# A change to a kernel

A Trainium2 kernel in Tile. Each change is traced through the code before it is run; then its result is given, and at the end why.

## The inputs

From the reference program:

~~~python
kernel_name = 'mk_prb_d1_jaxref_r8_6bbae1'
~~~

The reference program's inputs, by name, type and shape:

~~~text
L0_attn_x: float32 [32, 256, 128]
L0_attn_Wq: float32 [128, 128]
L0_attn_Wk: float32 [128, 128]
L0_attn_Wv: float32 [128, 128]
L0_attn_Wo: float32 [128, 128]
L0_ffn_ln1_w: float32 [128]
L0_ffn_ln1_b: float32 [128]
L0_ffn_in_proj_w: float32 [384, 128]
L0_ffn_in_proj_b: float32 [384]
L0_ffn_out_proj_w: float32 [128, 128]
L0_ffn_out_proj_b: float32 [128]
L0_ffn_ln2_w: float32 [128]
L0_ffn_ln2_b: float32 [128]
L0_ffn_router_w: float32 [8, 128]
L0_ffn_w1: float32 [8, 128, 256]
L0_ffn_w2: float32 [8, 256, 128]
~~~

## The kernel

This version passes the check below.

~~~python
import math
from contextlib import ExitStack
import numpy as np
import concourse.bass as bass
import concourse.tile as tile
from concourse import mybir
from concourse._compat import with_exitstack
from concourse.ap import dram_disjoint_views
F32 = mybir.dt.float32
BF16 = mybir.dt.bfloat16
I32 = mybir.dt.int32
AF = mybir.ActivationFunctionType
ALU = mybir.AluOpType
AX = mybir.AxisListType
PSUM = bass.MemoryType.PSUM
P = 128
NB = 32
SEQ = 256
NH, HD = 16, 8
NE, FF = 8, 256
NCHUNK = 16
NTILE = 64
BLK = 256
NBLK = 2 * NTILE * P // BLK + NE - 1
EPS = 1e-5
NEG = -1.0e30
C_ID = 0
C_HALF = C_ID + P
C_M4 = C_HALF + 2
C_CAUSAL = C_M4 + 4
C_IOTA = C_CAUSAL + 32
C_TRI = C_IOTA + NE
C_ONES = C_TRI + P
C_BLK = C_ONES + P
C_BEFORE = C_BLK + NBLK
C_CEN = C_BEFORE + NE * NE
C_ALL = C_CEN + P
def constants():
    c = np.zeros((P, C_ALL), np.float32)
    c[:, C_ID:C_ID + P] = np.eye(P)
    for n in range(NH):
        g, m = n // 2 % 2, n // 4 * 2 + n % 2
        for d in range(HD):
            o = C_CEN + 64 * g + 8 * m + d
            c[8 * n:8 * n + 8, o] -= 1.0 / HD
            c[8 * n + d, o] += 1.0
    p = np.arange(P)
    c[p, C_HALF + (p // 16) % 2] = 1.0
    c[p, C_M4 + (p // 8) % 4] = 1.0
    c[:, C_CAUSAL:C_CAUSAL + 32] = np.where(np.arange(32)[None, :] <= (p % 32)[:, None], 0.0, NEG)
    c[:, C_IOTA:C_IOTA + NE] = np.arange(NE) - NE
    c[:, C_TRI:C_TRI + P] = p[:, None] < p[None, :]
    c[:, C_ONES:C_ONES + P] = 1.0
    c[:, C_BLK:C_BLK + NBLK] = BLK * np.arange(NBLK)
    e = np.arange(NE)
    c[:, C_BEFORE:C_BEFORE + NE * NE] = (e[None, :] < e[:, None]).reshape(1, -1)
    return c
@with_exitstack
def block_kernel(
    ctx: ExitStack,
    tc: tile.TileContext,
    x: bass.AP,
    Wq: bass.AP,
    Wk: bass.AP,
    Wv: bass.AP,
    Wo: bass.AP,
    ln1_w: bass.AP,
    ln1_b: bass.AP,
    in_proj_w: bass.AP,
    in_proj_b: bass.AP,
    out_proj_w: bass.AP,
    out_proj_b: bass.AP,
    ln2_w: bass.AP,
    ln2_b: bass.AP,
    router_w: bass.AP,
    w1: bass.AP,
    w2: bass.AP,
    consts: bass.AP,
    out: bass.AP,
):
    nc = tc.nc
    ctx.enter_context(nc.allow_non_contiguous_dma(reason="vectors over partitions"))
    xv = x.rearrange("s (i c k) e -> i c s (k e)", c=4, k=4)
    cp = ctx.enter_context(tc.tile_pool(name="cp", bufs=1))
    cst = cp.tile([P, C_CEN], F32, name="cst")
    nc.sync.dma_start(cst, consts[:, 0:C_CEN])
    ident = cst[:, C_ID:C_ID + P]
    half = cst[:, C_HALF:C_HALF + 2]
    iota = cst[:, C_IOTA:C_IOTA + NE]
    xnT = cp.tile([P, NCHUNK, 512], F32, name="xnT")
    zx = cp.tile([P, NTILE, P], F32, name="zx")
    lg = cp.tile([P, NTILE, NE], F32, name="lg")
    dp = ctx.enter_context(tc.tile_pool(name="dp", bufs=1, space=bass.MemoryType.DRAM))
    resd = dp.tile([NB, SEQ, P], F32, name="resd")
    xsd = dp.tile([NBLK * BLK, P], F32, name="xsd")
    ysd = dp.tile([NBLK * BLK, P], F32, name="ysd")
    vald = dp.tile([NCHUNK, P, 4, 16 * (HD + 1)], F32, name="vald")
    posd = dp.tile([NB, SEQ, 2], I32, name="posd")
    gated = dp.tile([NB, SEQ, 2], F32, name="gated")
    xsd_views = dram_disjoint_views(xsd, 2 * NTILE)
    rv = resd.rearrange("s (i c k) e -> i c s (k e)", c=4, k=4)
    vec = cp.tile([P, 7], F32, name="vec")
    for n, v in enumerate((ln1_w, ln1_b, ln2_w, ln2_b)):
        nc.gpsimd.dma_start(vec[:, n:n + 1], v.rearrange("(p o) -> p o", o=1))
    nc.gpsimd.dma_start(vec[:, 4:7], in_proj_b.rearrange("(t p) -> p t", p=P))
    l1w, l1b, l2w, l2b = (vec[:, n:n + 1] for n in range(4))
    bq, bk, bv = (vec[:, n:n + 1] for n in range(4, 7))
    bout = cp.tile([P, P], F32, name="bout")
    nc.gpsimd.dma_start(bout, out_proj_b.partition_broadcast(P))
    identb = cp.tile([P, P], BF16, name="identb")
    nc.vector.tensor_copy(identb, ident)
    causalb = cp.tile([P, 32], BF16, name="causalb")
    nc.vector.tensor_copy(causalb, cst[:, C_CAUSAL:C_CAUSAL + 32])
    bk4 = cp.tile([P, 4], F32, name="bk4")
    nc.vector.tensor_scalar(bk4, cst[:, C_M4:C_M4 + 4], bk, None, ALU.mult)
    mhalf = cp.tile([P, 4, 1], F32, name="mhalf")
    nc.vector.memset(mhalf, -0.5)
    wqkv = cp.tile([P, 3, P], F32, name="wqkv")
    wo = cp.tile([P, P], F32, name="wo")
    inT = cp.tile([P, 3, P], F32, name="inT")
    outT = cp.tile([P, P], F32, name="outT")
    rT = cp.tile([P, NE], F32, name="rT")
    bh = ctx.enter_context(tc.tile_pool(name="bh", bufs=2))
    axs = ExitStack()
    ax = axs.enter_context(tc.tile_pool(name="ax", bufs=7))
    def load(i):
        xt = ax.tile([P, 4, P], F32, tag="xt", name=f"xt{i}")
        for c in range(4):
            nc.sync.dma_start(xt[32 * c:32 * c + 32].rearrange("s k e -> s (k e)"), xv[i, c])
        return xt
    AHEAD = 3
    xts = {i: load(i) for i in range(AHEAD)}
    with tc.tile_pool(name="ld", bufs=1) as ld, tc.tile_pool(name="pld", bufs=2, space=PSUM) as pld:
        ipw = ld.tile([P, 3, P], F32, name="ipw")
        nc.scalar.dma_start(ipw, in_proj_w.rearrange("(t p) e -> p t e", p=P))
        opw = ld.tile([P, P], F32, name="opw")
        nc.scalar.dma_start(opw, out_proj_w)
        rw = ld.tile([NE, P], F32, name="rw")
        nc.scalar.dma_start(rw, router_w)
        ccen = ld.tile([P, P], F32, name="ccen")
        nc.scalar.dma_start(ccen, consts[:, C_CEN:C_ALL])
        qkw = ld.tile([P, 2, P], F32, name="qkw")
        nc.scalar.dma_start(qkw[:, 0, :], Wq)
        nc.scalar.dma_start(qkw[:, 1, :], Wk)
        nc.scalar.dma_start(wqkv[:, 2, :], Wv)
        nc.scalar.dma_start(wo, Wo)
        pt = pld.tile([P, 4, P], F32, tag="pt", name="pt0")
        for n in range(3):
            nc.tensor.transpose(pt[:, n, :], ipw[:, n, :], ident)
        nc.tensor.transpose(pt[:, 3, :], opw, ident)
        nc.vector.tensor_copy(inT[:, 0:2, :], pt[:, 0:2, :])
        nc.vector.tensor_copy(
            inT[:, 2, :].rearrange("p (j g d) -> p j g d", j=4, g=4),
            pt[:, 2, :].rearrange("p (g j d) -> p j g d", j=4, g=4),
        )
        nc.vector.tensor_copy(outT, pt[:, 3, :])
        bvs = ld.tile([P, P], F32, name="bvs")
        nc.vector.tensor_copy(bvs, bv.to_broadcast([P, P]))
        pbo = pld.tile([P, P], F32, tag="pt", name="pbo")
        nc.tensor.matmul(pbo, bvs, outT, start=True, stop=True)
        nc.vector.tensor_tensor(bout, bout, pbo, ALU.add)
        pt = pld.tile([P, 4, P], F32, tag="pt", name="pt1")
        nc.tensor.transpose(pt[:, 0, :], qkw[:, 0, :], ident)
        nc.tensor.transpose(pt[:, 1, :], qkw[:, 1, :], ident)
        nc.tensor.transpose(pt[:, 2, 0:NE], rw, ident[0:NE, 0:NE])
        qkT = ld.tile([P, 2, P], F32, name="qkT")
        nc.vector.tensor_copy(qkT, pt[:, 0:2, :])
        nc.vector.tensor_copy(rT, pt[:, 2, 0:NE])
        pw = pld.tile([P, 2, P], F32, tag="pt", name="pw")
        for n in range(2):
            nc.tensor.matmul(pw[:, n, :], qkT[:, n, :], ccen, start=True, stop=True)
        nc.vector.tensor_copy(wqkv[:, 0:2, :], pw)
    pu = ctx.enter_context(tc.tile_pool(name="pu", bufs=4, space=PSUM))
    pw = ctx.enter_context(tc.tile_pool(name="pw", bufs=4, space=PSUM))
    def bank_u(shape, name):
        return pu.tile(shape, F32, tag="u", name=name)
    def bank_w(shape, name):
        return pw.tile(shape, F32, tag="w", name=name)
    NV = 3
    vaugs = []
    for n in range(NV):
        va = bh.tile([P, 2, NH, 32], F32, tag=f"va{n}", name=f"va{n}", bufs=1)
        nc.gpsimd.memset(va, 0.0)
        for h in range(2):
            nc.gpsimd.memset(va.rearrange("p i (m h) d -> p (i m) h d", h=2)[:, :, h, 16 + h:17 + h], 1.0)
        vaugs.append(va)
    NQ = 2
    qkts = []
    for n in range(NQ):
        qk = bh.tile([P, 2, 2, 2, 8, 16], F32, tag=f"qk{n}", name=f"qk{n}", bufs=1)
        nc.gpsimd.memset(qk, 0.0)
        for ti in range(2):
            nc.gpsimd.memset(qk[:, ti, 1].rearrange("p g m r -> p (g m) r")[:, :, 9:10], 1.0)
        qkts.append(qk)
    mts = []
    for n in range(2):
        mt = bh.tile([P, 2, P], F32, tag=f"mt{n}", name=f"mt{n}", bufs=1)
        nc.gpsimd.memset(mt, 0.0)
        mts.append(mt)
    apools = ExitStack()
    a1 = apools.enter_context(tc.tile_pool(name="a1", bufs=1))
    a2 = apools.enter_context(tc.tile_pool(name="a2", bufs=2))
    vs, vbs = [], []
    for n in range(2):
        v = a1.tile([P, 4, 4, 4, HD + 1], F32, tag=f"v{n}", name=f"v{n}")
        nc.gpsimd.memset(v.rearrange("p j k g d -> p (j k g) d")[:, :, HD:HD + 1], 1.0)
        vs.append(v)
        vb = a1.tile([P, 4, 4, 16 * (HD + 1)], F32, tag=f"vb{n}", name=f"vb{n}")
        nc.gpsimd.memset(vb, 0.0)
        vbs.append(vb)
    NZ = 32
    zero = a1.tile([P, 1, NBLK * BLK // NZ], F32, tag="zero", name="zero")
    nc.gpsimd.memset(zero, 0.0)
    xsz = xsd.rearrange("(p r) w -> p (r w)", p=P).rearrange("p (n w) -> p n w", n=NZ)
    def clear(n):
        nc.sync.dma_start(xsz[:, 3 * n:min(3 * n + 3, NZ)], zero.to_broadcast([P, min(3, NZ - 3 * n), NBLK * BLK // NZ]))
    rss, nrm, mvs, zns, hTs, qTs, kbt, scs, prs, pTs, wps, os, oTs, x1s, h2s = ({} for _ in range(15))
    def stats(src, tag, i, bufs=2):
        st = a2.tile([P, 4, 6], F32, tag="st", name=f"st{tag}{i}")
        mv = a2.tile([P, 4, 2], F32, tag=f"mv{tag}", name=f"mv{tag}{i}")
        for k in range(4):
            nc.vector.bn_stats(st[:, k, :], src[:, k, :])
            nc.vector.bn_aggr(mv[:, k, :], st[:, k, :])
        rs = a2.tile([P, 4, 1], F32, tag=f"rs{tag}", name=f"rs{tag}{i}")
        nc.gpsimd.tensor_scalar(rs, mv[:, :, 1:2], EPS, None, ALU.add)
        nc.gpsimd.tensor_tensor(rs, rs, mhalf, ALU.pow)
        return mv, rs
    def measure(i):
        mv, rs = stats(xts[i], "a", i)
        nb = a2.tile([P, 4, 1], F32, tag="nb", name=f"nb{i}")
        nc.gpsimd.tensor_tensor(nb, mv[:, :, 0:1], rs, ALU.mult)
        nc.gpsimd.tensor_scalar(nb, nb, -1.0, None, ALU.mult)
        r2 = a2.tile([P, 4, 1], F32, tag="r2", name=f"r2{i}")
        nc.gpsimd.tensor_tensor(r2, rs, rs, ALU.mult)
        nc.gpsimd.tensor_tensor(r2, r2, mv[:, :, 1:2], ALU.mult)
        nc.gpsimd.tensor_scalar(r2, r2, EPS, None, ALU.add)
        nc.gpsimd.tensor_tensor(r2, r2, mhalf, ALU.pow)
        nrm[i] = rs, nb, r2
    def tokens(i):
        return zx[:, 4 * i:4 * i + 4]
    def norms(i):
        rs, nb, r2 = nrm.pop(i)
        for k in range(4):
            nc.scalar.activation(
                tokens(i)[:, k, :], xts[i][:, k, :], AF.Identity, bias=nb[:, k, :], scale=rs[:, k, :]
            )
        zns[i] = a2.tile([P, 4, P], F32, tag="zn", name=f"zn{i}")
        nc.gpsimd.tensor_tensor(zns[i], tokens(i), r2.to_broadcast([P, 4, P]), ALU.mult)
    def transposed(src, tag, i):
        pt = bank_u([P, 4, P], f"pt{tag}{i}")
        for k in range(4):
            nc.tensor.transpose(pt[:, k, :], src[:, k, :], ident)
        return pt.rearrange("p k t -> p (k t)")
    def turn_in(i):
        nc.scalar.copy(xnT[:, i, :], transposed(tokens(i), "a", i))
        hTs[i] = a2.tile([P, 512], F32, tag="hT", name=f"hT{i}")
        nc.scalar.activation(hTs[i], transposed(zns.pop(i), "b", i), AF.Identity, bias=l1b, scale=l1w)
        nc.gpsimd.tensor_tensor(tokens(i), tokens(i), bout.unsqueeze(1).to_broadcast([P, 4, P]), ALU.add)
    def project_in(i):
        hT = hTs.pop(i)
        pk = bank_u([P, 512], f"pk{i}")
        nc.tensor.matmul(pk, inT[:, 1, :], hT, start=True, stop=True)
        kb = kbt[i] = a2.tile([P, 4, 512], F32, tag="kb", name=f"kb{i}")
        for j in range(4):
            m = cst[:, C_M4 + j:C_M4 + j + 1]
            nc.scalar.activation(kb[:, j, :], pk, AF.Identity, bias=bk4[:, j:j + 1], scale=m)
        pq = bank_u([P, 512], f"pq{i}")
        nc.tensor.matmul(pq, inT[:, 0, :], hT, start=True, stop=True)
        qTs[i] = a2.tile([P, 512], F32, tag="qT", name=f"qT{i}")
        nc.scalar.activation(qTs[i], pq, AF.Identity, bias=bq, scale=1.0)
        pv = bank_u([P, 4, 4, 32], f"pv{i}")
        for k in range(4):
            nc.tensor.matmul(pv[:, :, k, :], hT[:, k * P:(k + 1) * P], inT[:, 2, :], start=True, stop=True)
        nc.scalar.copy(
            vs[i % 2].rearrange("p j k g d -> p (j k g) d")[:, :, 0:HD],
            pv.rearrange("p j k (g d) -> p (j k g) d", d=HD),
        )
        nc.sync.dma_start(vald[i], vs[i % 2].rearrange("p j k g d -> p j (k g d)"))
    def spread(i):
        for j in range(4):
            nc.sync.dma_start(
                vbs[i % 2][32 * j:32 * j + 32, j], vald[i].rearrange("(c t) j w -> j t c w", c=4)[j]
            )
    def scores(i):
        qT, kb = qTs.pop(i), kbt.pop(i)
        sc = scs[i] = [bank_w([P, 4, P], f"sc{i}_{g}") for g in range(4)]
        for g in range(4):
            nc.tensor.matmul(
                sc[g].rearrange("p k (j t) -> p (k j) t", t=32),
                identb,
                causalb.unsqueeze(1).to_broadcast([P, 16, 32]),
                start=True,
                stop=True,
            )
        for k in range(4):
            for g in range(4):
                r = 32 * g
                for c in range(4):
                    o = k * P + 32 * c
                    nc.tensor.matmul(
                        sc[g][32 * c:32 * c + 32, k, :],
                        qT[r:r + 32, o:o + 32],
                        kb[r:r + 32, :, o:o + 32],
                        start=False,
                        stop=True,
                        skip_group_check=True,
                    )
        prs[i] = [
            a2.tile([P, 2, 16, 32], F32, tag=f"pr{h}", name=f"pr{i}_{h}", bufs=1) for h in range(2)
        ]
    def lessened(i, g):
        s = scs[i][g].rearrange("p k (j t) -> p (k j) t", t=32)
        mx = a2.tile([P, 16, 1], F32, tag="mx", name=f"mx{i}_{g}")
        nc.vector.tensor_reduce(mx, s, AX.X, ALU.max)
        nc.vector.tensor_tensor(prs[i][g // 2][:, g % 2], s, mx.to_broadcast([P, 16, 32]), ALU.subtract)
    def exponents(i, h):
        nc.scalar.activation(prs[i][h], prs[i][h], AF.Exp, scale=1.0 / math.sqrt(HD))
    def turn_weights(i, g):
        pT = a2.tile([P, 512], F32, tag="pT", name=f"pT{i}_{g}", bufs=5)
        pr = prs[i][g // 2][:, g % 2].rearrange("p (k j) t -> p k (j t)", k=4)
        nc.scalar.copy(pT, transposed(pr, f"p{g}_", i))
        pTs[i, g] = pT
    def weigh(i):
        vb = vbs[i % 2].rearrange("p j c (k g d) -> p k c g j d", k=4, g=4)
        wps[i] = []
        for h in range(2):
            po = bank_u([P, 2, 4, 4, HD + 1], f"po{i}_{h}")
            wps[i].append(po)
            for k in range(2):
                for g in range(4):
                    for c in range(4):
                        o = (2 * h + k) * P + 32 * c
                        nc.tensor.matmul(
                            po[32 * c:32 * c + 32, k, g],
                            pTs[i, g][:, o:o + 32],
                            vb[:, 2 * h + k, c, g],
                            start=True,
                            stop=True,
                        )
        for g in range(4):
            del pTs[i, g]
    def divide(i):
        o = os[i] = a2.tile([P, 4, P], F32, tag="o", name=f"o{i}", bufs=1)
        ov = o.rearrange("p (h k) (a d) -> p h (k a) d", h=2, d=HD)
        for h, po in enumerate(wps.pop(i)):
            pf = po.rearrange("p k g j d -> p (k g j) d")
            den = a2.tile([P, 32, 1], F32, tag="den", name=f"aden{i}_{h}")
            nc.vector.reciprocal(den, pf[:, :, HD:HD + 1])
            nc.vector.tensor_tensor(ov[:, h], pf[:, :, 0:HD], den.to_broadcast([P, 32, HD]), ALU.mult)
    def turn_out(i):
        oTs[i] = a2.tile([P, 512], F32, tag="oT", name=f"oT{i}", bufs=1)
        nc.scalar.copy(oTs[i], transposed(os.pop(i), "o", i))
    def project_out(i):
        oT = oTs.pop(i)
        px = bank_u([P, 4, P], f"px{i}")
        for k in range(4):
            nc.tensor.matmul(px[:, k, :], oT[:, k * P:(k + 1) * P], outT, start=True, stop=True)
        x1 = x1s[i] = a2.tile([P, 4, P], F32, tag="x1", name=f"x1{i}")
        nc.vector.tensor_tensor(x1, px, tokens(i), ALU.add)
        mvs[i], rss[i] = stats(x1, "c", i)
        xt = xts.pop(i)
        nc.gpsimd.tensor_tensor(xt, xt, x1, ALU.add)
        for c in range(4):
            nc.sync.dma_start(rv[i, c], xt[32 * c:32 * c + 32].rearrange("s k e -> s (k e)"))
    def normalise(i):
        x1, mv, rs = x1s.pop(i), mvs.pop(i), rss.pop(i)
        for k in range(4):
            nc.gpsimd.tensor_scalar(
                tokens(i)[:, k, :], x1[:, k, :], mv[:, k, 0:1], rs[:, k, :], ALU.subtract, ALU.mult
            )
    def turn_normed(i):
        h2s[i] = a2.tile([P, 512], F32, tag="h2", name=f"h2{i}")
        nc.scalar.activation(h2s[i], transposed(tokens(i), "c", i), AF.Identity, bias=l2b, scale=l2w)
    def logits(i):
        pl = bank_u([P, 4, NE], f"pl{i}")
        h2 = h2s.pop(i)
        for k in range(4):
            nc.tensor.matmul(pl[:, k, :], h2[:, k * P:(k + 1) * P], rT, start=True, stop=True)
        nc.vector.tensor_copy(lg[:, 4 * i:4 * i + 4, :], pl)
    def chunk(i):
        return 0 <= i < NCHUNK
    def first_rounds():
        for i in range(-4, NCHUNK):
            if chunk(i + 5) and i + 5 >= AHEAD:
                xts[i + 5] = load(i + 5)
            if 0 <= i < (NZ + 2) // 3:
                clear(i)
            if chunk(i + 2):
                turn_in(i + 2)
            if chunk(i - 1):
                turn_out(i - 1)
            if chunk(i):
                lessened(i, 2)
                lessened(i, 3)
                turn_weights(i, 0)
                turn_weights(i, 1)
                exponents(i, 1)
            if chunk(i + 1):
                spread(i + 1)
            if chunk(i + 2):
                project_in(i + 2)
            if i == NCHUNK - 1:
                project(0, 0)
            if chunk(i - 1):
                project_out(i - 1)
            if chunk(i):
                turn_weights(i, 2)
                turn_weights(i, 3)
            if chunk(i + 3):
                norms(i + 3)
            if chunk(i + 4):
                measure(i + 4)
            if i == NCHUNK - 1:
                project(0, 1)
            if chunk(i - 1):
                normalise(i - 1)
            if chunk(i + 1):
                scores(i + 1)
            if chunk(i - 2):
                turn_normed(i - 2)
            if chunk(i + 1):
                lessened(i + 1, 0)
                lessened(i + 1, 1)
                exponents(i + 1, 0)
            if chunk(i):
                weigh(i)
            if i == NCHUNK - 1:
                turn_qk(0)
            if chunk(i):
                divide(i)
            if chunk(i - 2):
                logits(i - 2)
            if i == NCHUNK - 2:
                gather(0)
                gather(1)
    def last_rounds():
        n = NCHUNK - 1
        yield turn_out(n)
        yield turn_normed(n - 1)
        yield project_out(n)
        yield logits(n - 1)
        yield normalise(n)
        yield turn_normed(n)
        yield logits(n)
    xs_all = xnT.rearrange("p i (k c s) -> p i c k s", k=4, c=4)
    NU = 2 * NB
    xs, ot, qas, kas, exs, pos, oas, res = {}, {}, {}, {}, {}, {}, {}, {}
    def gather(s):
        xs[s] = bh.tile([P, SEQ], F32, tag="xs", name=f"xs{s}", bufs=2)
        nc.gpsimd.tensor_copy(xs[s].rearrange("p (i c k) -> p i c k", c=4, k=4), xs_all[:, :, :, :, s])
    def fetch_residual(s):
        res[s] = b2.tile([P, 2, P], F32, tag="res", name=f"res{s}", bufs=NB // 2 + 4)
        nc.sync.dma_start(res[s], resd[s].rearrange("(i t) e -> t i e", t=P))
    def project(s, ti):
        pp = bank_w([P, 3, P], f"pp{s}_{ti}")
        nc.tensor.matmul(
            pp.rearrange("p n m -> p (n m)"), xs[s][:, ti * P:(ti + 1) * P],
            wqkv.rearrange("p n m -> p (n m)"), start=True, stop=True,
        )
        sq = bh.tile([P, 32, HD], F32, tag="sq", name=f"sq{s}_{ti}", bufs=1)
        pqk = pp[:, 0:2].rearrange("p n (a d) -> p (n a) d", d=HD)
        nc.scalar.activation(sq, pqk, AF.Square, scale=1.0 / math.sqrt(HD - 1))
        qk = qkts[s % NQ][:, ti].rearrange("p n g m r -> p (n g m) r")
        nc.scalar.copy(qk[:, :, 0:HD], pqk)
        vo = vaugs[s % NV][:, ti].rearrange("p (m h) d -> p m h d", h=2)
        pi = pp[:, 2].rearrange("p (m h d) -> p m h d", h=2, d=HD)
        for h in range(2):
            nc.vector.tensor_copy(vo[:, :, h, 8 * h:8 * h + 8], pi[:, :, h])
        nc.vector.tensor_reduce(qk[:, :, HD:HD + 1], sq, AX.X, ALU.add)
    def turn_qk(u):
        s, g = divmod(u, 2)
        pp = bank_w([P, 2, 2, P], f"pqk{u}")
        for n in range(2):
            for ti in range(2):
                nc.tensor.transpose(
                    pp[:, n, ti, :], qkts[s % NQ][:, ti, n, g].rearrange("p m r -> p (m r)"), ident
                )
        pp = pp.rearrange("p n t m -> p n (t m)")
        qas[u] = qa = bh.tile([P, SEQ], F32, tag="qa", name=f"qa{u}", bufs=4)
        nc.scalar.copy(qa, pp[:, 0, :])
        kas[u] = ka = bh.tile([P, 2, SEQ], F32, tag="ka", name=f"ka{u}", bufs=4)
        nc.vector.tensor_scalar(ka[:, 0, :], pp[:, 1, :], half[:, 0:1], None, ALU.mult)
        nc.scalar.activation(ka[:, 1, :], pp[:, 1, :], AF.Identity, scale=half[:, 1:2])
    def scores_of(t):
        sm, sT = [], []
        for x in range(2):
            if 0 <= t + LEAD + x < 8 * NU:
                y = t + LEAD + x
                sm.append((y, bank_w([P, 2, SEQ], f"sm{y}")))
            if 0 <= t + x < 8 * NU:
                y = t + x
                sT.append((y, bank_u([P, 2, SEQ], f"sT{y}")))
        for i in range(2):
            for y, sc in sm:
                u, h, r = y // 8, y // 4 % 2, 32 * (y % 4)
                nc.tensor.matmul(
                    sc[:, i, :], qas[u][r:r + 32, i * P:(i + 1) * P], kas[u][r:r + 32, h, :],
                    start=True, stop=True,
                )
            for y, sc in sT:
                u, h, r = y // 8, y // 4 % 2, 32 * (y % 4)
                nc.tensor.matmul(
                    sc[:, i, :], kas[u][r:r + 32, h, i * P:(i + 1) * P], qas[u][r:r + 32, :],
                    start=True, stop=True,
                )
        for y, sc in sm:
            o = 32 * (y % 4) + 16 * (y // 4 % 2) + 9
            nc.vector.tensor_reduce(mts[y // 8 % 2][:, :, o:o + 1], sc, AX.X, ALU.max, negate=True)
        for y, sc in sT:
            exs[y] = b2.tile([P, 2, SEQ], F32, tag="ex", name=f"ex{y}", bufs=10)
            nc.scalar.activation(exs[y], sc, AF.Exp, scale=1.0 / HD)
    def lessen(u):
        pm_ = bank_w([P, 2, P], f"pm{u}")
        for si in range(2):
            nc.tensor.transpose(pm_[:, si, :], mts[u % 2][:, si, :], ident)
        nc.vector.tensor_tensor(qas[u], qas[u], pm_.rearrange("p i s -> p (i s)"), ALU.add)
    def weigh_head(u, h):
        s, g = divmod(u, 2)
        if h == 0:
            pos[u] = bank_u([P, SEQ], f"pav{u}")
        for ti in range(2):
            for j in range(4):
                nc.tensor.matmul(
                    pos[u][32 * j:32 * j + 32, :],
                    vaugs[s % NV][:, ti, 4 * j + 2 * g + h, :],
                    exs[8 * u + 4 * h + j][:, ti, :],
                    start=(h == 0 and ti == 0),
                    stop=(h == 1 and ti == 1),
                )
        if h == 1:
            oas[u] = b2.tile([P, SEQ], F32, tag="oa", name=f"oa{u}")
            nc.scalar.copy(oas[u], pos.pop(u))
    def divide_unit(u):
        s, g = divmod(u, 2)
        pt = bank_u([P, 2, P], f"pt{u}")
        oa = oas.pop(u)
        for si in range(2):
            nc.tensor.transpose(pt[:, si, :], oa[:, si * P:(si + 1) * P], ident)
        ptv = pt.rearrange("p i (j r) -> p (i j) r", r=32)
        den = b2.tile([P, 8, 2], F32, tag="den", name=f"den{u}")
        nc.vector.reciprocal(den, ptv[:, :, 16:18])
        if g == 0:
            ot[s] = b2.tile([P, 2, P], F32, tag="ot", name=f"ot{s}")
        nc.vector.tensor_tensor(
            ot[s].rearrange("p i (j g h d) -> p (i j) g h d", g=2, h=2, d=HD)[:, :, g],
            ptv[:, :, 0:16].rearrange("p a (h d) -> p a h d", d=HD),
            den.unsqueeze(3).to_broadcast([P, 8, 2, HD]),
            ALU.mult,
        )
    def turn(s):
        pt = bank_w([P, 2, P], f"po{s}")
        o = ot.pop(s)
        for si in range(2):
            nc.tensor.transpose(pt[:, si, :], o[:, si, :], ident)
        oT = b2.tile([P, SEQ], F32, tag="oT", name=f"boT{s}")
        nc.vector.tensor_copy(oT, pt.rearrange("p i s -> p (i s)"))
        return oT
    def close(s, oT):
        py = bank_w([P, 2, P], f"py{s}")
        for i in range(2):
            nc.tensor.matmul(py[:, i, :], oT[:, i * P:(i + 1) * P], wo, start=True, stop=True)
        nc.vector.tensor_tensor(res[s], res[s], py, ALU.add)
        part(s)
    gt = {}
    def r_tile(name, *shape, dt=F32):
        gt[name] = r1.tile([P, *shape], dt, tag=name, name=name)
        return gt[name]
    all8 = [P, NTILE, NE]
    io = iota.unsqueeze(1).to_broadcast(all8)
    def over8(ap):
        return ap.to_broadcast(all8)
    def first_max(src, m, oh):
        t = gt["t"]
        yield nc.vector.tensor_reduce(m, src, AX.X, ALU.max)
        yield nc.vector.tensor_tensor(t, src, over8(m), ALU.is_equal)
        yield nc.vector.tensor_tensor(t, t, io, ALU.mult)
        yield nc.vector.tensor_reduce(gt["m"], t, AX.X, ALU.min)
        yield nc.vector.tensor_tensor(oh, io, over8(gt["m"]), ALU.is_equal)
    def route():
        m = r_tile("m", NTILE, 1)
        t = r_tile("t", NTILE, NE)
        gates = r_tile("gates", NTILE, 2)
        oh1, oh2 = r_tile("oh1", NTILE, NE), r_tile("oh2", NTILE, NE)
        yield nc.vector.tensor_reduce(m, lg, AX.X, ALU.max)
        yield nc.vector.tensor_tensor(lg, lg, over8(m), ALU.subtract)
        yield nc.scalar.activation(lg, lg, AF.Exp)
        yield nc.vector.tensor_reduce(m, lg, AX.X, ALU.add)
        yield nc.vector.reciprocal(m, m)
        yield nc.vector.tensor_tensor(lg, lg, over8(m), ALU.mult)
        yield from first_max(lg, gates[:, :, 0:1], oh1)
        yield nc.vector.scalar_tensor_tensor(lg, oh1, -2.0, lg, ALU.mult, ALU.add)
        yield from first_max(lg, gates[:, :, 1:2], oh2)
        a, b = r_tile("cnt0", NTILE, NE), r_tile("cnt1", NTILE, NE)
        yield nc.vector.tensor_tensor(a, oh1, oh2, ALU.add)
        d = 1
        while d < NTILE:
            yield nc.vector.tensor_tensor(b[:, d:], a[:, d:], a[:, 0:NTILE - d], ALU.add)
            yield nc.gpsimd.tensor_copy(b[:, 0:d], a[:, 0:d])
            a, b = b, a
            d *= 2
        pc = bank_w([P, 2, NE], "pc")
        nc.tensor.matmul(pc[:, 0, :], cst[:, C_TRI:C_TRI + P], a[:, NTILE - 1, :], start=True, stop=True)
        nc.tensor.matmul(pc[:, 1, :], cst[:, C_ONES:C_ONES + P], a[:, NTILE - 1, :], start=True, stop=True)
        n8 = r_tile("n8", 2, NE)
        yield nc.vector.tensor_copy(n8, pc)
        cmp1 = r_tile("cmp1", NE, NBLK)
        blks = cst[:, C_BLK:C_BLK + NBLK]
        yield nc.vector.tensor_tensor(
            cmp1,
            n8[:, 1, :].unsqueeze(2).to_broadcast([P, NE, NBLK]),
            blks.unsqueeze(1).to_broadcast([P, NE, NBLK]),
            ALU.is_gt,
        )
        nb = r_tile("nb", NE, 1)
        yield nc.vector.tensor_reduce(nb, cmp1, AX.X, ALU.add)
        yield nc.vector.tensor_scalar(nb, nb, float(BLK), None, ALU.mult)
        cmp2 = r_tile("cmp2", NE, NE)
        before = cst[:, C_BEFORE:C_BEFORE + NE * NE].rearrange("p (a b) -> p a b", b=NE)
        yield nc.vector.tensor_tensor(
            cmp2, before, nb.rearrange("p e o -> p o e").to_broadcast([P, NE, NE]), ALU.mult
        )
        base = r_tile("base", NE, 1)
        yield nc.vector.tensor_reduce(base, cmp2, AX.X, ALU.add)
        yield nc.vector.tensor_tensor(nb, base, nb, ALU.add)
        yield nc.vector.tensor_tensor(
            cmp1.rearrange("p e n -> p (e n)").rearrange("p (n e) -> p n e", e=NE),
            blks.unsqueeze(2).to_broadcast([P, NBLK, NE]),
            nb.rearrange("p e o -> p o e").to_broadcast([P, NBLK, NE]),
            ALU.is_ge,
        )
        eb = r_tile("eb", NBLK, 1)
        yield nc.vector.tensor_reduce(
            eb, cmp1.rearrange("p e n -> p (e n)").rearrange("p (n e) -> p n e", e=NE), AX.X, ALU.add
        )
        ebi = r_tile("ebi", NBLK, 1, dt=I32)
        yield nc.vector.tensor_scalar(ebi, eb, float(NE - 1), None, ALU.min)
        yield nc.vector.tensor_tensor(
            n8[:, 0, :], n8[:, 0, :], base.rearrange("p e o -> p (e o)"), ALU.add
        )
        yield nc.vector.tensor_scalar(n8[:, 0, :], n8[:, 0, :], -1.0, None, ALU.add)
        yield nc.vector.tensor_tensor(a, a, n8[:, 0:1, :].to_broadcast(all8), ALU.add)
        posi = r_tile("posi", NTILE, 2, dt=I32)
        for n, oh in enumerate((oh1, oh2)):
            yield nc.vector.tensor_tensor(oh, oh, a, ALU.mult)
            yield nc.vector.tensor_reduce(m, oh, AX.X, ALU.add)
            yield nc.vector.tensor_copy(posi[:, :, n:n + 1], m)
        for name, dram, src, dt in (("posb", posd, posi, I32), ("gateb", gated, gates, F32)):
            dv = dram.rearrange("s (i c k) u -> c s i (k u)", c=4, k=4)
            for c in range(4):
                nc.sync.dma_start(dv[c], src[32 * c:32 * c + 32].rearrange("p (i k) u -> p i (k u)", k=4))
            dst = r_tile(name, NB, 2, 2, dt=dt)
            for ti in range(2):
                nc.sync.dma_start(dst[:, :, ti, :], dram[:, ti * P:(ti + 1) * P, :].rearrange("s t u -> t s u"))
        for n in range(2):
            for k in range(NTILE):
                yield nc.gpsimd.indirect_dma_start(
                    xsd_views[n * NTILE + k],
                    bass.IndirectOffsetOnAxis(ap=posi[:, k, n:n + 1], axis=0),
                    zx[:, k, :],
                    None,
                )
    xb, wb, hb, yb = {}, {}, {}, {}
    def fetch(n):
        xb[n] = c2.tile([P, 2, P], F32, tag="xb", name=f"xb{n}", bufs=5)
        nc.gpsimd.dma_start(xb[n], xsd[n * BLK:(n + 1) * BLK].rearrange("(p j) w -> p j w", j=2))
        e = nc.sync.value_load(gt["ebi"][0:1, n, :], min_val=0, max_val=NE - 1)
        w1b = c2.tile([P, FF], F32, tag="w1b", name=f"w1b{n}", bufs=5)
        w2b = c2.tile([P, 2, P], F32, tag="w2b", name=f"w2b{n}", bufs=5)
        nc.sync.dma_start(w1b, w1[bass.ds(e, 1)].rearrange("o p f -> p (o f)"))
        nc.sync.dma_start(w2b, w2[bass.ds(e, 1)].rearrange("o (f p) h -> p (o f) h", p=P))
        wb[n] = w1b, w2b
    def enter(n):
        px = bank_u([P, 2, P], f"px{n}")
        for j in range(2):
            nc.tensor.transpose(px[:, j, :], xb[n][:, j, :], ident)
        del xb[n]
        hb[n] = c2.tile([P, BLK], F32, tag="xT", name=f"xT{n}")
        nc.scalar.activation(
            hb[n], px.rearrange("p j t -> p (j t)"), AF.Identity, bias=l2b, scale=l2w
        )
    def hidden(n):
        ph = bank_w([P, 2, BLK], f"ph{n}")
        xT = hb.pop(n)
        for f in range(2):
            nc.tensor.matmul(ph[:, f, :], wb[n][0][:, f * P:(f + 1) * P], xT, start=True, stop=True)
        yb[n] = c2.tile([P, 2, BLK], F32, tag="ge", name=f"ge{n}")
        nc.scalar.activation(yb[n], ph, AF.Gelu)
    def leave(n):
        pe = bank_u([P, 2, P], f"pe{n}")
        ge, w2b = yb.pop(n), wb.pop(n)[1]
        for j in range(2):
            for f in range(2):
                nc.tensor.matmul(
                    pe[:, j, :], ge[:, f, j * P:(j + 1) * P], w2b[:, f, :], start=(f == 0), stop=(f == 1)
                )
        ye = c2.tile([P, 2, P], F32, tag="ye", name=f"ye{n}", bufs=3)
        nc.vector.tensor_copy(ye, pe)
        nc.gpsimd.dma_start(ysd[n * BLK:(n + 1) * BLK].rearrange("(p j) h -> p j h", j=2), ye)
    def experts():
        for n in range(4):
            fetch(n)
        for n in range(-2, NBLK):
            if n >= 0 and n + 4 < NBLK:
                fetch(n + 4)
            if n + 2 < NBLK:
                enter(n + 2)
            if 0 <= n + 1 < NBLK:
                hidden(n + 1)
            if n >= 0:
                leave(n)
    yg = {}
    left = {s: 2 for s in range(NB)}
    def part(s):
        left[s] -= 1
        if left[s] == 0:
            nc.sync.dma_start(out[s].rearrange("(i t) e -> t i e", t=P), res.pop(s))
    def combine():
        for s in range(NB + BEHIND):
            if s < NB:
                yg[s] = b2.tile([P, 2, 2, P], F32, tag="yg", name=f"yg{s}", bufs=BEHIND + 1)
                for ti in range(2):
                    for n in range(2):
                        yield nc.gpsimd.indirect_dma_start(
                            yg[s][:, ti, n, :],
                            None,
                            ysd,
                            bass.IndirectOffsetOnAxis(ap=gt["posb"][:, s, ti, n:n + 1], axis=0),
                        )
            if s >= BEHIND:
                z = s - BEHIND
                while z not in res:
                    yield True
                y = yg.pop(z)
                yf = y.rearrange("p i n e -> p (i n) e")
                gf = gt["gateb"][:, z].rearrange("p i n -> p (i n)").unsqueeze(2).to_broadcast([P, 4, P])
                nc.gpsimd.tensor_tensor(yf, yf, gf, ALU.mult)
                for n in range(2):
                    nc.gpsimd.tensor_tensor(res[z], res[z], y[:, :, n, :], ALU.add)
                part(z)
    BEHIND = 2
    LEAD = 14
    oTb = {}
    todo = []
    def some(n):
        while n > 0 and todo:
            if next(todo[0], None) is None:
                todo.pop(0)
            else:
                n -= 1
    def step(t):
        u, x = divmod(t, 8)
        scores_of(t)
        if x == 0:
            if u % 2 == 1 and 0 <= (u - 3) // 2 < NB:
                oTb[(u - 3) // 2] = turn((u - 3) // 2)
            if u % 2 == 0 and 0 <= (u - 4) // 2 < NB:
                close((u - 4) // 2, oTb.pop((u - 4) // 2))
            if 0 <= u - 1 < NU:
                weigh_head(u - 1, 1)
        if x == 2:
            if 1 <= u // 2 + 2 < NB:
                project(u // 2 + 2, u % 2)
            if 0 <= u - 1 < NU:
                divide_unit(u - 1)
            if 0 <= u + 1 < NU:
                lessen(u + 1)
        if x == 4:
            if 0 <= u < NU:
                weigh_head(u, 0)
            if u % 2 == 0 and 2 <= u // 2 + 3 < NB:
                gather(u // 2 + 3)
            if u % 2 == 0 and 0 <= u // 2 < NB:
                fetch_residual(u // 2)
        if x == 6 and 1 <= u + 3 < NU:
            turn_qk(u + 3)
    with tc.manual_schedule():
        first_rounds()
        rest = last_rounds()
        for t in range(-LEAD, 0, 2):
            next(rest, None)
            step(t)
        assert next(rest, 0) == 0
        apools.close()
        axs.close()
        r1 = ctx.enter_context(tc.tile_pool(name="r1", bufs=1))
        b2 = ctx.enter_context(tc.tile_pool(name="b2", bufs=2))
        c2 = ctx.enter_context(tc.tile_pool(name="c2", bufs=2))
        todo.append(route())
        for t in range(0, 8 * NU + 20, 2):
            u, x = divmod(t, 8)
            if u == NU // 2 and x == 0:
                some(1000)
                experts()
                todo.append(combine())
            if u < NU // 2:
                some((2, 1, 1, 0)[x // 2] if t < 96 else (3, 3, 2, 0)[x // 2])
            else:
                some((1, 1, 1, 2)[x // 2])
            step(t)
        some(1000)
_INS = [
    "L0_attn_x", "L0_attn_Wq", "L0_attn_Wk", "L0_attn_Wv", "L0_attn_Wo", "L0_ffn_ln1_w", "L0_ffn_ln1_b",
    "L0_ffn_in_proj_w", "L0_ffn_in_proj_b", "L0_ffn_out_proj_w", "L0_ffn_out_proj_b", "L0_ffn_ln2_w",
    "L0_ffn_ln2_b", "L0_ffn_router_w", "L0_ffn_w1", "L0_ffn_w2",
]
def kernel(**inputs):
    import concourse.bacc as _bacc
    from concourse.bass_utils import run_bass_kernel_spmd as _run
    nc = _bacc.Bacc("TRN2", target_bir_lowering=False, num_devices=1)
    arrays, args = {}, []
    for name, a in [*((n, inputs[n]) for n in _INS), ("consts", constants())]:
        a = np.ascontiguousarray(a)
        arrays[f"in_{name}_dram"] = a
        args.append(nc.dram_tensor(f"in_{name}_dram", a.shape, mybir.dt.from_np(a.dtype), kind="ExternalInput").ap())
    args.append(nc.dram_tensor("out_0_dram", (NB, SEQ, P), F32, kind="ExternalOutput").ap())
    with tile.TileContext(nc) as tc:
        block_kernel(tc, *args)
    r = _run(nc, [arrays], core_ids=[0])
    return r.results[0]["out_0_dram"]
~~~

## The check

Each version is built for the chip and then run in the instruction-level simulator with its race detector on. The run must end, and the outputs must be finite and agree with the reference within bounds. A version can fail by a data race, a semaphore race, a deadlock, NaN or inf, wrong values, a read of memory that it has not written, or a refusal by the build. The simulator fills memory that was never written with NaN and refuses most reads of bytes that still belong to an earlier tile. Tile gives a tile its slot at its first write; tiles of one tag take their slots in the order in which the code first writes them, while other ready work may be reordered; a deadlock over slots is found when the kernel is built.

## Change 1, to the kernel above

~~~diff
--- before.py
+++ after.py
@@ -83,7 +83,6 @@
     xv = x.rearrange("s (i c k) e -> i c s (k e)", c=4, k=4)
     cp = ctx.enter_context(tc.tile_pool(name="cp", bufs=1))
     cst = cp.tile([P, C_CEN], F32, name="cst")
-    nc.sync.dma_start(cst, consts[:, 0:C_CEN])
     ident = cst[:, C_ID:C_ID + P]
     half = cst[:, C_HALF:C_HALF + 2]
     iota = cst[:, C_IOTA:C_IOTA + NE]
@@ -100,21 +99,13 @@
     xsd_views = dram_disjoint_views(xsd, 2 * NTILE)
     rv = resd.rearrange("s (i c k) e -> i c s (k e)", c=4, k=4)
     vec = cp.tile([P, 7], F32, name="vec")
-    for n, v in enumerate((ln1_w, ln1_b, ln2_w, ln2_b)):
-        nc.gpsimd.dma_start(vec[:, n:n + 1], v.rearrange("(p o) -> p o", o=1))
-    nc.gpsimd.dma_start(vec[:, 4:7], in_proj_b.rearrange("(t p) -> p t", p=P))
     l1w, l1b, l2w, l2b = (vec[:, n:n + 1] for n in range(4))
     bq, bk, bv = (vec[:, n:n + 1] for n in range(4, 7))
     bout = cp.tile([P, P], F32, name="bout")
-    nc.gpsimd.dma_start(bout, out_proj_b.partition_broadcast(P))
     identb = cp.tile([P, P], BF16, name="identb")
-    nc.vector.tensor_copy(identb, ident)
     causalb = cp.tile([P, 32], BF16, name="causalb")
-    nc.vector.tensor_copy(causalb, cst[:, C_CAUSAL:C_CAUSAL + 32])
     bk4 = cp.tile([P, 4], F32, name="bk4")
-    nc.vector.tensor_scalar(bk4, cst[:, C_M4:C_M4 + 4], bk, None, ALU.mult)
     mhalf = cp.tile([P, 4, 1], F32, name="mhalf")
-    nc.vector.memset(mhalf, -0.5)
     wqkv = cp.tile([P, 3, P], F32, name="wqkv")
     wo = cp.tile([P, P], F32, name="wo")
     inT = cp.tile([P, 3, P], F32, name="inT")
@@ -128,23 +119,35 @@
         for c in range(4):
             nc.sync.dma_start(xt[32 * c:32 * c + 32].rearrange("s k e -> s (k e)"), xv[i, c])
         return xt
-    AHEAD = 3
-    xts = {i: load(i) for i in range(AHEAD)}
-    with tc.tile_pool(name="ld", bufs=1) as ld, tc.tile_pool(name="pld", bufs=2, space=PSUM) as pld:
-        ipw = ld.tile([P, 3, P], F32, name="ipw")
-        nc.scalar.dma_start(ipw, in_proj_w.rearrange("(t p) e -> p t e", p=P))
-        opw = ld.tile([P, P], F32, name="opw")
+    pu = ctx.enter_context(tc.tile_pool(name="pu", bufs=4, space=PSUM))
+    pw = ctx.enter_context(tc.tile_pool(name="pw", bufs=4, space=PSUM))
+    def bank_u(shape, name):
+        return pu.tile(shape, F32, tag="u", name=name)
+    def bank_w(shape, name):
+        return pw.tile(shape, F32, tag="w", name=name)
+    late = xnT[:, NCHUNK - 2:NCHUNK].rearrange("p i t -> p (i t)").rearrange("p (n m) -> p n m", m=P)
+    ipw, opw, qkw, rw, bvs = late[:, 0:3], late[:, 3], late[:, 4:6], late[0:NE, 6], late[:, 7]
+    qkT, ccen = zx[:, NTILE - 2:NTILE], zx[:, NTILE - 3]
+    def loads():
+        xts[0] = load(0)
+        for n, v in enumerate((ln1_w, ln1_b, ln2_w, ln2_b)):
+            nc.scalar.dma_start(vec[:, n:n + 1], v.rearrange("(p o) -> p o", o=1))
+        nc.scalar.dma_start(vec[:, 4:7], in_proj_b.rearrange("(t p) -> p t", p=P))
+        nc.sync.dma_start(cst, consts[:, 0:C_CEN])
+        nc.sync.dma_start(ipw, in_proj_w.rearrange("(t p) e -> p t e", p=P))
         nc.scalar.dma_start(opw, out_proj_w)
-        rw = ld.tile([NE, P], F32, name="rw")
-        nc.scalar.dma_start(rw, router_w)
-        ccen = ld.tile([P, P], F32, name="ccen")
-        nc.scalar.dma_start(ccen, consts[:, C_CEN:C_ALL])
-        qkw = ld.tile([P, 2, P], F32, name="qkw")
-        nc.scalar.dma_start(qkw[:, 0, :], Wq)
-        nc.scalar.dma_start(qkw[:, 1, :], Wk)
-        nc.scalar.dma_start(wqkv[:, 2, :], Wv)
-        nc.scalar.dma_start(wo, Wo)
-        pt = pld.tile([P, 4, P], F32, tag="pt", name="pt0")
+        nc.scalar.dma_start(bout, out_proj_b.partition_broadcast(P))
+        xts[1] = load(1)
+        nc.sync.dma_start(qkw[:, 0, :], Wq)
+        nc.sync.dma_start(qkw[:, 1, :], Wk)
+        nc.sync.dma_start(rw, router_w)
+        xts[2] = load(2)
+        nc.sync.dma_start(ccen, consts[:, C_CEN:C_ALL])
+        nc.sync.dma_start(wqkv[:, 2, :], Wv)
+        nc.sync.dma_start(wo, Wo)
+    def set_in():
+        nc.vector.tensor_scalar(bk4, cst[:, C_M4:C_M4 + 4], bk, None, ALU.mult)
+        pt = bank_u([P, 4, P], "pt0")
         for n in range(3):
             nc.tensor.transpose(pt[:, n, :], ipw[:, n, :], ident)
         nc.tensor.transpose(pt[:, 3, :], opw, ident)
@@ -154,67 +157,50 @@
             pt[:, 2, :].rearrange("p (g j d) -> p j g d", j=4, g=4),
         )
         nc.vector.tensor_copy(outT, pt[:, 3, :])
-        bvs = ld.tile([P, P], F32, name="bvs")
         nc.vector.tensor_copy(bvs, bv.to_broadcast([P, P]))
-        pbo = pld.tile([P, P], F32, tag="pt", name="pbo")
+        pbo = bank_u([P, P], "pbo")
         nc.tensor.matmul(pbo, bvs, outT, start=True, stop=True)
         nc.vector.tensor_tensor(bout, bout, pbo, ALU.add)
-        pt = pld.tile([P, 4, P], F32, tag="pt", name="pt1")
+    def set_rest():
+        pt = bank_w([P, 4, P], "pt1")
         nc.tensor.transpose(pt[:, 0, :], qkw[:, 0, :], ident)
         nc.tensor.transpose(pt[:, 1, :], qkw[:, 1, :], ident)
         nc.tensor.transpose(pt[:, 2, 0:NE], rw, ident[0:NE, 0:NE])
-        qkT = ld.tile([P, 2, P], F32, name="qkT")
         nc.vector.tensor_copy(qkT, pt[:, 0:2, :])
         nc.vector.tensor_copy(rT, pt[:, 2, 0:NE])
-        pw = pld.tile([P, 2, P], F32, tag="pt", name="pw")
+        pb = bank_w([P, 2, P], "pqkw")
         for n in range(2):
-            nc.tensor.matmul(pw[:, n, :], qkT[:, n, :], ccen, start=True, stop=True)
-        nc.vector.tensor_copy(wqkv[:, 0:2, :], pw)
-    pu = ctx.enter_context(tc.tile_pool(name="pu", bufs=4, space=PSUM))
-    pw = ctx.enter_context(tc.tile_pool(name="pw", bufs=4, space=PSUM))
-    def bank_u(shape, name):
-        return pu.tile(shape, F32, tag="u", name=name)
-    def bank_w(shape, name):
-        return pw.tile(shape, F32, tag="w", name=name)
-    NV = 3
-    vaugs = []
-    for n in range(NV):
-        va = bh.tile([P, 2, NH, 32], F32, tag=f"va{n}", name=f"va{n}", bufs=1)
-        nc.gpsimd.memset(va, 0.0)
-        for h in range(2):
-            nc.gpsimd.memset(va.rearrange("p i (m h) d -> p (i m) h d", h=2)[:, :, h, 16 + h:17 + h], 1.0)
-        vaugs.append(va)
-    NQ = 2
-    qkts = []
-    for n in range(NQ):
-        qk = bh.tile([P, 2, 2, 2, 8, 16], F32, tag=f"qk{n}", name=f"qk{n}", bufs=1)
-        nc.gpsimd.memset(qk, 0.0)
-        for ti in range(2):
-            nc.gpsimd.memset(qk[:, ti, 1].rearrange("p g m r -> p (g m) r")[:, :, 9:10], 1.0)
-        qkts.append(qk)
-    mts = []
-    for n in range(2):
-        mt = bh.tile([P, 2, P], F32, tag=f"mt{n}", name=f"mt{n}", bufs=1)
-        nc.gpsimd.memset(mt, 0.0)
-        mts.append(mt)
+            nc.tensor.matmul(pb[:, n, :], qkT[:, n, :], ccen, start=True, stop=True)
+        nc.vector.tensor_copy(wqkv[:, 0:2, :], pb)
+    NV, NQ = 3, 2
+    vaugs = [bh.tile([P, 2, NH, 32], F32, tag=f"va{n}", name=f"va{n}", bufs=1) for n in range(NV)]
+    mts = [bh.tile([P, 2, P], F32, tag=f"mt{n}", name=f"mt{n}", bufs=1) for n in range(2)]
+    qkts = [bh.tile([P, 2, 2, 2, 8, 16], F32, tag=f"qk{n}", name=f"qk{n}", bufs=1) for n in range(NQ)]
+    def set_second(n):
+        if n < NV:
+            va = vaugs[n]
+            nc.gpsimd.memset(va, 0.0)
+            for h in range(2):
+                nc.gpsimd.memset(va.rearrange("p i (m h) d -> p (i m) h d", h=2)[:, :, h, 16 + h:17 + h], 1.0)
+        if n < 2:
+            nc.gpsimd.memset(mts[n], 0.0)
+            nc.gpsimd.memset(qkts[n], 0.0)
+            for ti in range(2):
+                nc.gpsimd.memset(qkts[n][:, ti, 1].rearrange("p g m r -> p (g m) r")[:, :, 9:10], 1.0)
     apools = ExitStack()
     a1 = apools.enter_context(tc.tile_pool(name="a1", bufs=1))
     a2 = apools.enter_context(tc.tile_pool(name="a2", bufs=2))
-    vs, vbs = [], []
-    for n in range(2):
-        v = a1.tile([P, 4, 4, 4, HD + 1], F32, tag=f"v{n}", name=f"v{n}")
-        nc.gpsimd.memset(v.rearrange("p j k g d -> p (j k g) d")[:, :, HD:HD + 1], 1.0)
-        vs.append(v)
-        vb = a1.tile([P, 4, 4, 16 * (HD + 1)], F32, tag=f"vb{n}", name=f"vb{n}")
-        nc.gpsimd.memset(vb, 0.0)
-        vbs.append(vb)
+    vs = [a1.tile([P, 4, 4, 4, HD + 1], F32, tag=f"v{n}", name=f"v{n}") for n in range(2)]
+    vbs = [a1.tile([P, 4, 4, 16 * (HD + 1)], F32, tag=f"vb{n}", name=f"vb{n}") for n in range(2)]
+    def set_values(n):
+        nc.gpsimd.memset(vs[n].rearrange("p j k g d -> p (j k g) d")[:, :, HD:HD + 1], 1.0)
+        nc.gpsimd.memset(vbs[n], 0.0)
     NZ = 32
     zero = a1.tile([P, 1, NBLK * BLK // NZ], F32, tag="zero", name="zero")
-    nc.gpsimd.memset(zero, 0.0)
     xsz = xsd.rearrange("(p r) w -> p (r w)", p=P).rearrange("p (n w) -> p n w", n=NZ)
     def clear(n):
         nc.sync.dma_start(xsz[:, 3 * n:min(3 * n + 3, NZ)], zero.to_broadcast([P, min(3, NZ - 3 * n), NBLK * BLK // NZ]))
-    rss, nrm, mvs, zns, hTs, qTs, kbt, scs, prs, pTs, wps, os, oTs, x1s, h2s = ({} for _ in range(15))
+    xts, rss, nrm, mvs, zns, hTs, qTs, kbt, scs, prs, pTs, wps, os, oTs, x1s, h2s = ({} for _ in range(16))
     def stats(src, tag, i, bufs=2):
         st = a2.tile([P, 4, 6], F32, tag="st", name=f"st{tag}{i}")
         mv = a2.tile([P, 4, 2], F32, tag=f"mv{tag}", name=f"mv{tag}{i}")
@@ -362,10 +348,10 @@
         nc.gpsimd.tensor_tensor(xt, xt, x1, ALU.add)
         for c in range(4):
             nc.sync.dma_start(rv[i, c], xt[32 * c:32 * c + 32].rearrange("s k e -> s (k e)"))
-    def normalise(i):
+    def normalise(i, eng=nc.gpsimd):
         x1, mv, rs = x1s.pop(i), mvs.pop(i), rss.pop(i)
         for k in range(4):
-            nc.gpsimd.tensor_scalar(
+            eng.tensor_scalar(
                 tokens(i)[:, k, :], x1[:, k, :], mv[:, k, 0:1], rs[:, k, :], ALU.subtract, ALU.mult
             )
     def turn_normed(i):
@@ -380,8 +366,17 @@
     def chunk(i):
         return 0 <= i < NCHUNK
     def first_rounds():
-        for i in range(-4, NCHUNK):
-            if chunk(i + 5) and i + 5 >= AHEAD:
+        loads()
+        nc.vector.memset(mhalf, -0.5)
+        measure(0)
+        nc.gpsimd.tensor_copy(identb, ident)
+        nc.gpsimd.tensor_copy(causalb, cst[:, C_CAUSAL:C_CAUSAL + 32])
+        norms(0)
+        set_in()
+        measure(1)
+        set_values(0)
+        for i in range(-2, NCHUNK):
+            if chunk(i + 5):
                 xts[i + 5] = load(i + 5)
             if 0 <= i < (NZ + 2) // 3:
                 clear(i)
@@ -406,6 +401,13 @@
             if chunk(i):
                 turn_weights(i, 2)
                 turn_weights(i, 3)
+            if i == -2:
+                set_rest()
+            if i == -1:
+                set_values(1)
+                nc.gpsimd.memset(zero, 0.0)
+            if 3 <= i < 3 + NV:
+                set_second(i - 3)
             if chunk(i + 3):
                 norms(i + 3)
             if chunk(i + 4):
@@ -439,7 +441,7 @@
         yield turn_normed(n - 1)
         yield project_out(n)
         yield logits(n - 1)
-        yield normalise(n)
+        yield normalise(n, nc.vector)
         yield turn_normed(n)
         yield logits(n)
     xs_all = xnT.rearrange("p i (k c s) -> p i c k s", k=4, c=4)
@@ -483,10 +485,11 @@
         nc.scalar.activation(ka[:, 1, :], pp[:, 1, :], AF.Identity, scale=half[:, 1:2])
     def scores_of(t):
         sm, sT = [], []
+        for x in range(2 if t >= 0 else 4 if t % 4 == 2 and t < -2 else 2 if t == -2 else 0):
+            if t + LEAD + x < 8 * NU:
+                y = t + LEAD + x
+                sm.append((y, (bank_w if x < 2 else bank_u)([P, 2, SEQ], f"sm{y}")))
         for x in range(2):
-            if 0 <= t + LEAD + x < 8 * NU:
-                y = t + LEAD + x
-                sm.append((y, bank_w([P, 2, SEQ], f"sm{y}")))
             if 0 <= t + x < 8 * NU:
                 y = t + x
                 sT.append((y, bank_u([P, 2, SEQ], f"sT{y}")))
~~~

### Trace

1. The diff, hunk by hunk.
   - Setup: the `cst`, `vec`, `bout` DMAs and the `identb`, `causalb`, `bk4`, `mhalf` writes leave the top.
   - PSUM pools `pu`/`pw` (4 + 4 banks) open earlier; pools `ld` and `pld` vanish.
   - `ipw, opw, qkw, rw, bvs` become views of `xnT` chunks 14–15; `qkT, ccen` become views of `zx` rows 61–63.
   - `loads`, `set_in`, `set_rest`, `set_second`, `set_values` become functions; `xts` joins the dict tuple.
   - `normalise` gains `eng`.
   - `first_rounds` gets a prologue, starts at `i = -2`, and calls `set_rest` (i=-2), `set_values(1)` and the `zero` memset (i=-1), and `set_second` (i=3..5).
   - `last_rounds` uses `nc.vector` for `normalise(15)`.
   - `scores_of` regroups the max scores for negative t, some into `bank_u`.

2. Do the removed setup writes come back before their reads? `loads()` runs first and fills `vec`, `cst`, `ipw`, `opw`, `bout`, `qkw`, `rw`, `ccen`, `wqkv[:, 2]`, `wo`. `mhalf` is memset before `measure(0)`, whose `stats` raises to it. `identb` and `causalb` are copied by GpSimd, SBUF to SBUF, before `scores(0)` at i=-1. `bk4` is written at the head of `set_in`, before `project_in(0)` at i=-2. Each read has an earlier writer.

3. Are the borrowed regions overwritten too early? `late` covers 2 × 512 = 1024 columns, viewed as eight blocks of 128: 0–2 `ipw`, 3 `opw`, 4–5 `qkw`, 6 `rw` on 8 partitions, 7 `bvs`. The first other writes are `turn_in(14)` at i=12 and `turn_in(15)` at i=13. `set_in` precedes the loop and `set_rest` is at i=-2. For `zx`, rows 60–63 are `tokens(15)`, first written by `norms(15)` at i=12, long after `ccen` and `qkT` are used. The views keep the tiles' own names, so Tile sees the write-after-read. Closed.

4. Does the shortened loop skip a stage? Formerly i=-4 gave `measure(0)`, and i=-3 gave `norms(0)`, `measure(1)`. The prologue now does those three in that order. At i=-2: `load(3)`, `turn_in(0)`, `project_in(0)`, `norms(1)`, `measure(2)`. Loads 0, 1 and 2 are in `loads`. At i=10 `load(15)` is last. Nothing is lost.

5. PSUM: `set_in` takes two `u` banks, and `set_rest` takes two `w` banks. Each has its copy or add written straight after. `pt0` and `pt1` are 4 × 128 × 4 = 2048 bytes, one bank each. The pools total eight banks, with no `pld` beside them.

6. Does `scores_of` still cover units 0 to 13? t=-14: `t % 4` is 2, so four, y=0..3. t=-12: none. t=-10: y=4..7. t=-8: none. t=-6: y=8..11. t=-4: none. t=-2: two, y=12,13. t=0: y=14,15. The heads of unit 1 (y=8 on) need `turn_qk(1)`, issued where u+3=1 and x=6, which is t=-10; t=-6 is later. `lessen(0)` runs at t=-6, after y=7. Each t=-14 step asks for two `w` and two `u` banks, consumed by reductions in the same call. Coverage is exact.

7. Second-stage constants: `set_second(0..2)` at i=3..5 writes all three `vaugs`, both `mts` and both `qkts`. The first use is `project(0, 0)` at i=15. `zero` is memset at i=-1 and `clear(0)` is at i=0. `normalise(15)` on VectorE takes two fp32 pointer scalars, which the Trainium skill's VectorE page allows, requiring that they share a dtype.

8. Who writes the ones column of `vs[n]` before its first read? `set_values(0)` stands in the prologue, so `vs[0]` is complete before `project_in(0)` at i=-2. For `vs[1]`, the body order at i=-1 is `turn_in(1)`, `spread(0)`, `project_in(1)`, and only further down `if i == -1: set_values(1)`. `project_in(1)` does `nc.scalar.copy(vs[i % 2]...[:, :, 0:HD], ...)`, filling columns 0–7 of each group of 9, then `nc.sync.dma_start(vald[i], vs[i % 2]...)`, which sends all 9. Column 8 of `vs[1]` is written by no earlier line: the removed setup loop held that memset, and the replacement comes after the DMA in program order.

9. Could reordering rescue step 8? Dependencies follow code order: the DMA reads, the later memset writes, so the edge is write-after-read and holds the memset behind the DMA. No other tile was given that space before, since `a1` opens with no freed pool preceding it, so the bytes are never-written and read as NaN.

10. Where does it go? At i=0 `spread(1)` copies `vald[1]` into the diagonal blocks of `vbs[1]`. `weigh(1)` at i=1 multiplies those columns, so `po[..., HD]` is NaN, and `divide(1)` takes its reciprocal and spreads NaN over chunk 1's tokens. Later uses of `vs[1]` (chunks 3, 5, ...) find 1.0, but chunk 1 is already spoiled. `vbs[1]` itself is memset at i=-1, ahead of `spread(1)`, so only the ones column is at fault.

11. Weighing: borrowed regions, bank use and score regrouping close. Step 8 is certain on every schedule. The root is a never-written read, and since the bytes hold the NaN fill rather than another tile's data, the forecast is that NaN surfaces on the way through chunk 1's values, with a reported unwritten read as the alternative name.

Verdict before the run: it produces NaN or inf (chance of passing: 3 in 100).

### Result

The version read memory that it had not written, or went out of bounds.

~~~text
RuntimeError: Attempt to read data for sbuf tensor v1_107 (id: 29) accessed memory that's partially uninitialized
~~~

## Trying a fix

Step 8 of the trace found this fault. `v1_107` in the message is the tile named `v1`, that is `vs[1]`. The partly uninitialized bytes are its unwritten column `HD`, sent by the `vald[1]` DMA. The repair must place `set_values(1)` ahead of `project_in(1)`.

~~~diff
--- before.py
+++ after.py
@@ -404,6 +404,6 @@
             if i == -2:
                 set_rest()
+                set_values(1)
             if i == -1:
-                set_values(1)
                 nc.gpsimd.memset(zero, 0.0)
             if 3 <= i < 3 + NV:
~~~

At i=-2 `set_values(1)` writes the ones column of `vs[1]` and all of `vbs[1]`. The copy and DMA of `project_in(1)` come at i=-1, and `spread(1)` at i=0, so both follow their memsets. No tile or bank is added, and `zero` is still set before `clear(0)`. The remaining risk is a second fault behind the first, in the borrowed views or in the four score banks at negative t, but the order recounted there holds. Chance of passing: 91 in 100.

The patched version passed the check.

The run passed, which confirms that the one-round move suffices; the patched version was not run on a chip. Only the memset of `vs[1]` had to move: that of `vbs[1]` at i=-1 already stood ahead of `spread(1)`, so the words before the run that all of `set_values(1)` must move were too strict. The GpSimd memsets of `vs[1]` and `vbs[1]` now stand ahead of that engine's work in `norms(1)` and `measure(2)`; the rest of the change stays. They could also stand beside `set_values(0)` or directly above `project_in` at i=-1. No run tested the other hunks alone.

## Why change 1 failed

The deciding rule comes from the check: a version can fail by a read of memory that it has not written, and here the DMA's read of `vs[1]` was refused. Tile orders a read and a write of the same bytes as the code does, so it cannot bring a later memset ahead of the read. Before the change, the setup loop wrote the last column of both `vs` tiles ahead of `first_rounds()`.

A chip's output would likely be wrong (not run): by the code, whatever that column held would go through `vald[1]` and `vbs[1]` into the denominators that `divide(1)` inverts, spoiling chunk 1.

The trace in hindsight. The cause was right, but the outcome named was not: the run ended in a refused read, not NaN. Step 8 decided it.

Step 9's "read as NaN" and step 11's "NaN surfaces on the way" did not come about: the simulator refused the read of `v1` itself; step 11 did name an unwritten read as the alternative. The path of step 10 through `weigh(1)` and `divide(1)` follows the code but was not reached. Step 6's "units 0 to 13" is false: y = 0 to 13 are heads of units 0 and 1.

The patched version keeps the borrowed `xnT` and `zx` regions, the shorter loop and the regrouped scores, and its pass agrees with steps 3 to 6 on those. The trace named no second fault, and none showed.

To carry over. When setup memsets move into a pipelined loop, compare the first round in which each buffer is read with the round, and the place within it, of its memset; check every copy of a double buffer, down to columns that the main write leaves out.
